# Final FFN stage: the split of hidden scaling between the Scalar and Vector engines, and the residual and output store done in pairs of row tiles

A Trainium2 kernel in raw Bass, reviewed for correctness before it was run.

## The reference

~~~python
import numpy as np
import jax
import jax.numpy as jnp
def _softmax(x, axis=-1):
    return jax.nn.softmax(x, axis=axis)
def _gelu(x):
    return jax.nn.gelu(x, approximate=True)
def _silu(x):
    return jax.nn.silu(x)
def _sigmoid(x):
    return jax.nn.sigmoid(x)
def _layernorm(x, axis=-1, eps=1e-05):
    m = jnp.mean(x, axis=axis, keepdims=True)
    v = jnp.var(x, axis=axis, keepdims=True)
    return (x - m) / jnp.sqrt(v + eps)
def _scatter_add(tgt, idx, src, axis=0):
    return tgt.at[idx].add(src)
def _segment_sum(src, seg, n):
    return jax.ops.segment_sum(src, seg, n)
kernel_name = 'mk_flamingo_gated_d2_seqx_r4_679b9d'
def setup_inputs(seed: int=0):
    np.random.seed(seed)
    _w = jnp.asarray
    def _rec_inputs():
        import jax
        import jax.numpy as jnp
        _rk = jax.random.key(seed)
        x = 7.22e-05 + 1 * jax.random.normal(jax.random.fold_in(_rk, 1), (4, 1024, 256), jnp.float32)
        _lenS = 1024 - jax.random.randint(jax.random.fold_in(_rk, 7), (4,), 0, max(1, 1024 // 4) + 1, jnp.int32)
        _lenS2 = 77 - jax.random.randint(jax.random.fold_in(_rk, 8), (4,), 0, max(1, 77 // 4) + 1, jnp.int32)
        _ctx_768P = jax.random.normal(jax.random.fold_in(_rk, 11), (4, 16, 192), jnp.float32)
        _ctx_768c = jax.random.dirichlet(jax.random.fold_in(_rk, 511), 0.3 * jnp.ones((16,), jnp.float32), (4, 77))
        _ctx_768t = jnp.einsum('bsk,bkd->bsd', _ctx_768c, _ctx_768P)
        _ctx_768t = _ctx_768t * jax.lax.rsqrt(jnp.mean(jnp.square(_ctx_768t)) + 1e-12) * 0.953939
        ctx_768 = -0.000191848 + 0.999787 * (_ctx_768t + 0.3 * jax.random.normal(jax.random.fold_in(_rk, 611), (4, 77, 192), jnp.float32))
        _g = jax.random.normal(jax.random.fold_in(_rk, 9001), (2, 2), jnp.float32)
        _g = jnp.sign(_g) * jnp.maximum(jnp.abs(_g), 1.0) + (_g == 0) * 1.0
        g_xattn = _g[0]
        g_ffn = _g[1]
        return (x, ctx_768, g_xattn, g_ffn)
    x, ctx_768, g_xattn, g_ffn = _rec_inputs()
    def _L0_xattn_setup():
        import jax, jax.numpy as jnp
        import numpy as np
        NUM_HEADS = 16
        CLAMP = 10000.0
        key = jax.random.key(seed)
        ks = jax.random.split(key, 8)
        B, Nq, Nkv, Cq, Ckv = (4, 512, 512, 256, 192)
        s_q = 1.0 / np.sqrt(Cq)
        s_kv = 1.0 / np.sqrt(Ckv)
        return {'query': jax.random.normal(ks[0], (B, Nq, Cq), jnp.float32), 'key_value': jax.random.normal(ks[1], (B, Nkv, Ckv), jnp.float32), 'Wq': jax.random.normal(ks[2], (Cq, Cq), jnp.float32) * s_q, 'bq': jnp.zeros((Cq,), jnp.float32), 'Wk': jax.random.normal(ks[3], (Ckv, Cq), jnp.float32) * s_kv, 'bk': jnp.zeros((Cq,), jnp.float32), 'Wv': jax.random.normal(ks[4], (Ckv, Cq), jnp.float32) * s_kv, 'bv': jnp.zeros((Cq,), jnp.float32), 'Wo': jax.random.normal(ks[5], (Cq, Cq), jnp.float32) * s_q, 'bo': jnp.zeros((Cq,), jnp.float32)}
    _L0_xattn_all = _L0_xattn_setup()
    _L0_xattn_in = {k: v for k, v in _L0_xattn_all.items() if k in ('Wq', 'bq', 'Wk', 'bk', 'Wv', 'bv', 'Wo', 'bo')}
    del _L0_xattn_all
    def _L0_ffn_setup():
        import jax, jax.numpy as jnp
        import numpy as np
        TOP_K = 2
        key = jax.random.key(seed)
        ks = jax.random.split(key, 6)
        B, L, D, E, F = (2, 512, 256, 8, 1024)
        x = jax.random.normal(ks[0], (B, L, D), dtype=jnp.float32)
        Wg = jax.random.normal(ks[1], (D, E), dtype=jnp.float32) * D ** (-0.5)
        W1 = jax.random.normal(ks[2], (E, D, F), dtype=jnp.float32) * D ** (-0.5)
        b1 = jnp.zeros((E, F), dtype=jnp.float32)
        W2 = jax.random.normal(ks[3], (E, F, D), dtype=jnp.float32) * F ** (-0.5)
        b2 = jnp.zeros((E, D), dtype=jnp.float32)
        return {'x': x, 'Wg': Wg, 'W1': W1, 'b1': b1, 'W2': W2, 'b2': b2}
    _L0_ffn_all = _L0_ffn_setup()
    _L0_ffn_in = {k: v for k, v in _L0_ffn_all.items() if k in ('Wg', 'W1', 'b1', 'W2', 'b2')}
    del _L0_ffn_all
    def _L1_xattn_setup():
        import jax, jax.numpy as jnp
        import numpy as np
        NUM_HEADS = 16
        HEAD_DIM = 64
        INNER = NUM_HEADS * HEAD_DIM
        QUERY_DIM = 256
        CONTEXT_DIM = 192
        SCALE = HEAD_DIM ** (-0.5)
        key = jax.random.key(seed)
        ks = jax.random.split(key, 6)
        B, NQ, NKV = (8, 256, 512)
        query = jax.random.normal(ks[0], (B, NQ, QUERY_DIM), dtype=jnp.float32)
        context = jax.random.normal(ks[1], (B, NKV, CONTEXT_DIM), dtype=jnp.float32)
        w_q = jax.random.normal(ks[2], (QUERY_DIM, INNER), dtype=jnp.float32) * QUERY_DIM ** (-0.5)
        w_kv = jax.random.normal(ks[3], (CONTEXT_DIM, 2 * INNER), dtype=jnp.float32) * CONTEXT_DIM ** (-0.5)
        w_out = jax.random.normal(ks[4], (INNER, QUERY_DIM), dtype=jnp.float32) * INNER ** (-0.5)
        b_out = jax.random.normal(ks[5], (QUERY_DIM,), dtype=jnp.float32) * 0.01
        return {'query': query, 'context': context, 'w_q': w_q, 'w_kv': w_kv, 'w_out': w_out, 'b_out': b_out}
    _L1_xattn_all = _L1_xattn_setup()
    _L1_xattn_in = {k: v for k, v in _L1_xattn_all.items() if k in ('w_q', 'w_kv', 'w_out', 'b_out')}
    del _L1_xattn_all
    def _L1_ffn_setup():
        import jax, jax.numpy as jnp
        import numpy as np
        def _ste(w, w_q):
            return w + jax.lax.stop_gradient(w_q - w)
        def quantize_w8_per(w, axis):
            amax = jnp.clip(jnp.max(jnp.abs(w), axis=axis, keepdims=True), 1e-08, None)
            scale = 127.0 / amax
            w_q = jnp.clip(jnp.round(w * scale), -128.0, 127.0) / scale
            return _ste(w, w_q)
        def quantize_a16(x):
            amax = jnp.clip(jnp.max(jnp.abs(x)), 1e-08, None)
            scale = 32767.0 / amax
            x_q = jnp.clip(jnp.round(x * scale), -32768.0, 32767.0) / scale
            return _ste(x, x_q)
        key = jax.random.key(seed)
        k1, k2, k3 = jax.random.split(key, 3)
        d_model, d_ff = (256, 1024)
        x = jax.random.normal(k1, (4, 512, d_model), dtype=jnp.float32)
        W_in = jax.random.normal(k2, (d_model, d_ff), dtype=jnp.float32) / np.sqrt(d_model)
        b_in = jnp.zeros((d_ff,), dtype=jnp.float32)
        W_out = jax.random.normal(k3, (d_ff, d_model), dtype=jnp.float32) / np.sqrt(d_ff)
        b_out = jnp.zeros((d_model,), dtype=jnp.float32)
        return {'x': x, 'W_in': W_in, 'b_in': b_in, 'W_out': W_out, 'b_out': b_out}
    _L1_ffn_all = _L1_ffn_setup()
    _L1_ffn_in = {k: v for k, v in _L1_ffn_all.items() if k in ('W_in', 'b_in', 'W_out', 'b_out')}
    del _L1_ffn_all
    return {'x': x, 'ctx_768': ctx_768, 'g_xattn': g_xattn, 'g_ffn': g_ffn, 'L0_xattn_Wq': _L0_xattn_in['Wq'], 'L0_xattn_bq': _L0_xattn_in['bq'], 'L0_xattn_Wk': _L0_xattn_in['Wk'], 'L0_xattn_bk': _L0_xattn_in['bk'], 'L0_xattn_Wv': _L0_xattn_in['Wv'], 'L0_xattn_bv': _L0_xattn_in['bv'], 'L0_xattn_Wo': _L0_xattn_in['Wo'], 'L0_xattn_bo': _L0_xattn_in['bo'], 'L0_ffn_Wg': _L0_ffn_in['Wg'], 'L0_ffn_W1': _L0_ffn_in['W1'], 'L0_ffn_b1': _L0_ffn_in['b1'], 'L0_ffn_W2': _L0_ffn_in['W2'], 'L0_ffn_b2': _L0_ffn_in['b2'], 'L1_xattn_w_q': _L1_xattn_in['w_q'], 'L1_xattn_w_kv': _L1_xattn_in['w_kv'], 'L1_xattn_w_out': _L1_xattn_in['w_out'], 'L1_xattn_b_out': _L1_xattn_in['b_out'], 'L1_ffn_W_in': _L1_ffn_in['W_in'], 'L1_ffn_b_in': _L1_ffn_in['b_in'], 'L1_ffn_W_out': _L1_ffn_in['W_out'], 'L1_ffn_b_out': _L1_ffn_in['b_out']}
def reference(x, ctx_768, g_xattn, g_ffn, L0_xattn_Wq, L0_xattn_bq, L0_xattn_Wk, L0_xattn_bk, L0_xattn_Wv, L0_xattn_bv, L0_xattn_Wo, L0_xattn_bo, L0_ffn_Wg, L0_ffn_W1, L0_ffn_b1, L0_ffn_W2, L0_ffn_b2, L1_xattn_w_q, L1_xattn_w_kv, L1_xattn_w_out, L1_xattn_b_out, L1_ffn_W_in, L1_ffn_b_in, L1_ffn_W_out, L1_ffn_b_out):
    import jax
    import jax.numpy as jnp
    def _L0_xattn_ref(query, key_value, Wq, bq, Wk, bk, Wv, bv, Wo, bo):
        import jax, jax.numpy as jnp
        import numpy as np
        NUM_HEADS = 16
        CLAMP = 10000.0
        B, Nq, Cq = query.shape
        Nkv = key_value.shape[1]
        H = NUM_HEADS
        D = Cq // H
        scale = D ** (-0.5)
        q = (query @ Wq + bq).reshape(B, Nq, H, D).transpose(0, 2, 1, 3)
        k = (key_value @ Wk + bk).reshape(B, Nkv, H, D).transpose(0, 2, 1, 3)
        v = (key_value @ Wv + bv).reshape(B, Nkv, H, D).transpose(0, 2, 1, 3)
        attn = jnp.einsum('bhqd,bhkd->bhqk', q, k) * scale
        attn = jnp.clip(attn, -CLAMP, CLAMP)
        attn = jax.nn.softmax(attn, axis=-1)
        attn = jnp.where(jnp.any(jnp.isnan(attn)), jnp.asarray(1.0 / Nkv, attn.dtype), attn)
        x = jnp.einsum('bhqk,bhkd->bqhd', attn, v).reshape(B, Nq, Cq)
        return x @ Wo + bo
    def _L0_ffn_ref(x, Wg, W1, b1, W2, b2):
        import jax, jax.numpy as jnp
        import numpy as np
        TOP_K = 2
        b, l, d = x.shape
        E = Wg.shape[1]
        xt = x.reshape(b * l, d)
        N = xt.shape[0]
        S = jax.nn.sigmoid(xt @ Wg)
        G, I = jax.lax.top_k(S, TOP_K)
        h = jax.nn.gelu(jnp.einsum('nd,edf->enf', xt, W1) + b1[:, None, :])
        y = jnp.einsum('enf,efd->end', h, W2) + b2[:, None, :]
        combine = jnp.zeros((N, E), dtype=x.dtype).at[jnp.arange(N)[:, None], I].add(G)
        out = jnp.einsum('ne,end->nd', combine, y)
        return out.reshape(b, l, d)
    def _L1_xattn_ref(query, context, w_q, w_kv, w_out, b_out):
        import jax, jax.numpy as jnp
        import numpy as np
        NUM_HEADS = 16
        HEAD_DIM = 64
        INNER = NUM_HEADS * HEAD_DIM
        QUERY_DIM = 256
        CONTEXT_DIM = 192
        SCALE = HEAD_DIM ** (-0.5)
        B, NQ, _ = query.shape
        NKV = context.shape[1]
        q = query @ w_q
        kv = context @ w_kv
        k, v = jnp.split(kv, 2, axis=-1)
        q = q.reshape(B, NQ, NUM_HEADS, HEAD_DIM).transpose(0, 2, 1, 3)
        k = k.reshape(B, NKV, NUM_HEADS, HEAD_DIM).transpose(0, 2, 1, 3)
        v = v.reshape(B, NKV, NUM_HEADS, HEAD_DIM).transpose(0, 2, 1, 3)
        scores = jnp.einsum('bhqd,bhkd->bhqk', q, k) * SCALE
        attn = jax.nn.softmax(scores, axis=-1)
        out = jnp.einsum('bhqk,bhkd->bhqd', attn, v)
        out = out.transpose(0, 2, 1, 3).reshape(B, NQ, INNER)
        return out @ w_out + b_out
    def _L1_ffn_ref(x, W_in, b_in, W_out, b_out):
        import jax, jax.numpy as jnp
        import numpy as np
        def _ste(w, w_q):
            return w + jax.lax.stop_gradient(w_q - w)
        def quantize_w8_per(w, axis):
            amax = jnp.clip(jnp.max(jnp.abs(w), axis=axis, keepdims=True), 1e-08, None)
            scale = 127.0 / amax
            w_q = jnp.clip(jnp.round(w * scale), -128.0, 127.0) / scale
            return _ste(w, w_q)
        def quantize_a16(x):
            amax = jnp.clip(jnp.max(jnp.abs(x)), 1e-08, None)
            scale = 32767.0 / amax
            x_q = jnp.clip(jnp.round(x * scale), -32768.0, 32767.0) / scale
            return _ste(x, x_q)
        W_in_sim = quantize_w8_per(W_in, axis=0)
        W_out_sim = quantize_w8_per(W_out, axis=1)
        x_sim = quantize_a16(x)
        hidden = jax.nn.gelu(x_sim @ W_in_sim + b_in, approximate=False)
        hidden_sim = quantize_a16(hidden)
        out = hidden_sim @ W_out_sim + b_out
        return out
    x = x + jnp.tanh(g_xattn[0]) * _L0_xattn_ref(_layernorm(x, axis=-1), ctx_768, L0_xattn_Wq, L0_xattn_bq, L0_xattn_Wk, L0_xattn_bk, L0_xattn_Wv, L0_xattn_bv, L0_xattn_Wo, L0_xattn_bo)
    x = x + jnp.tanh(g_ffn[0]) * _L0_ffn_ref(_layernorm(x, axis=-1), L0_ffn_Wg, L0_ffn_W1, L0_ffn_b1, L0_ffn_W2, L0_ffn_b2)
    x = x + jnp.tanh(g_xattn[1]) * _L1_xattn_ref(_layernorm(x, axis=-1), ctx_768, L1_xattn_w_q, L1_xattn_w_kv, L1_xattn_w_out, L1_xattn_b_out)
    x = x + jnp.tanh(g_ffn[1]) * _L1_ffn_ref(_layernorm(x, axis=-1), L1_ffn_W_in, L1_ffn_b_in, L1_ffn_W_out, L1_ffn_b_out)
    return x
_drawn_inputs = setup_inputs
def setup_inputs(seed=0):
    import zlib
    import numpy as np
    out = dict(_drawn_inputs(seed))
    spreads = {'g_ffn': (-1.0, 0.2),
     'L0_xattn_bq': (0.0, 0.1),
     'L0_xattn_bk': (0.0, 0.8),
     'L0_xattn_bv': (0.0, 0.1),
     'L0_xattn_bo': (0.0, 0.1),
     'L0_ffn_b1': (0.0, 0.1),
     'L0_ffn_b2': (0.0, 0.1),
     'L1_ffn_b_in': (0.0, 0.1),
     'L1_ffn_b_out': (0.0, 0.1)}
    factors = {'L1_xattn_b_out': 7.419}
    for name, (base, spread) in spreads.items():
        noise = np.random.default_rng([zlib.crc32(name.encode()), seed]).standard_normal(out[name].shape)
        drawn = base * np.exp(spread * noise) if base else spread * noise
        out[name] = jnp.asarray(drawn.astype(out[name].dtype))
    for name, factor in factors.items():
        out[name] = (out[name] * factor).astype(out[name].dtype)
    return out
~~~

## The kernel before

This version passed the check below.

Parts that the change does not touch are left out, as marked.

~~~python
from contextlib import ExitStack
import concourse.bass as bass
from concourse import mybir
F32 = mybir.dt.float32
BF16 = mybir.dt.bfloat16
I32 = mybir.dt.int32
I16 = mybir.dt.int16
U32 = mybir.dt.uint32
ALU = mybir.AluOpType
ACT = mybir.ActivationFunctionType
AX = mybir.AxisListType.X
RMAX = bass.bass_isa.ReduceOp.max
P = 128
B, N, D = 4, 1024, 256
KEYS, DC = 77, 192
TILES = B * N // P
TPB = N // P
KD = D // P
HEADS = 16
ROWS = HEADS * KEYS
RCH = -(-ROWS // P)
CTX_K = [(0, P), (P, DC - P)]
REPS = 3
HPB = 6
SB = [(j * HPB, min(HEADS, (j + 1) * HPB)) for j in range(-(-HEADS // HPB))]
E, F, TOPK = 8, 1024, 2
FCH = F // P
SLOT_T = 256
SUB = SLOT_T // P
NST = (B * N * TOPK + E * (SLOT_T - 1)) // SLOT_T
NSUB = NST * SUB
EPS = 1e-5
CLAMP = 10000.0
MAGIC = 1.5 * 2.0 ** 23
# ... lines 35 to 40 left out
class Mem:
    def __init__(self, nc, ctx, sems, tag):
        self.nc, self.ctx, self.sems, self.tag = nc, ctx, sems, tag
    def sb(self, name, shape, dt=F32):
        return self.ctx.enter_context(self.nc.sbuf_tensor(f"{self.tag}_{name}", shape, dt))
    def ps(self, name, shape, dt=F32):
        return self.ctx.enter_context(self.nc.psum_tensor(f"{self.tag}_{name}", shape, dt))
    def sem(self, name):
        self.sems.append(self.nc.alloc_semaphore(name=f"{self.tag}_{name}"))
# ... lines 50 to 68 left out
def prologue(nc, io, C):
    with ExitStack() as ctx:
# ... lines 71 to 102 left out
        def _(dve):
            dve.memset(C.ctxT[DC - P:DC - P + 1, 1, :, :], 1.0).then_inc(ones_row, 1)
            for b in range(B):
                dve.wait_ge(turned, 2 * (b + 1))
                for k, (at, n) in enumerate(CTX_K):
                    dve.tensor_copy(C.ctxT[0:n, k, b, :], ps[0:n, b % 2, k * KEYS:(k + 1) * KEYS]).then_inc(copied, 1)
            dve.wait_ge(copied, 2 * B)
            dve.wait_ge(ones_row, 1)
        @block.scalar
        def _(act):
            act.wait_ge(loaded, 48)
            act.activation(C.gate[:, :], g_row[:, :], ACT.Tanh).then_inc(tanh_done, 1)
            act.wait_ge(tanh_done, 1)
def attention(nc, C, x_in, x_out, w, gate_col, split, v_dram):
# ... lines 117 to 121 left out
    NSB = len(SB)
# ... lines 123 to 125 left out
    RING, SKEW, NZ = 8, 3, 3
    with ExitStack() as ctx:
# ... lines 128 to 176 left out
        N_WEIGHTS = 5
# ... lines 178 to 236 left out
        def _(pool):
# ... lines 238 to 264 left out
            def slot(T, t, b):
# ... lines 266 to 268 left out
                if has(T):
                    pool.wait_ge(s["xn_done"], T + 1)
                    pool.tensor_tensor(x[:, t, :], x[:, t, :], gbo[:, :], ALU.add).then_inc(s["xb_done"], 1)
                    pool.wait_ge(s["hi_done"], 2 * T + 1)
                    w1, w2 = split["w1s"], split["w2s"]
# ... lines 274 to 446 left out
        def _(dve):
# ... lines 448 to 451 left out
            def ln_mean(T, u):
                dve.bn_aggr(mv[:, u, :], stats[:, u, :]).then_inc(s["mean_done"], 1)
                dve.wait_ge(s["mean_done"], T + 1)
                dve.tensor_scalar(veps[:, u:u + 1], mv[:, u, 1:2], EPS, None, ALU.add).then_inc(s["veps_done"], 1)
            def ln(T, u, r):
                dve.wait_ge(s["rstd_done"], T + 1)
# ... lines 458 to 484 left out
            def sums(T, v):
                dve.wait_ge(s["exp_done"], T + 1)
                dve.tensor_reduce(ssum[:, :], z[:, T % NZ, :].rearrange("p (h k) -> p h k", k=KEYS), AX,
                                  ALU.add).then_inc(s["sum_done"], 1)
                dve.wait_ge(s["sum_done"], T + 1)
                wait(dve, s["norm_done"], T - 1)
# ... lines 491 to 497 left out
            def slot(T, t, b):
# ... lines 499 to 511 left out
                if has(T - SKEW):
# ... lines 513 to 518 left out
                    dve.scalar_tensor_tensor(out=xo[:, v, :], in0=ps_o, scalar=C.gate[:, gate_col:gate_col + 1],
                                             in1=x[:, (t - SKEW) % RING, :], op0=ALU.mult,
                                             op1=ALU.add).then_inc(s["xo_done"], 1)
                if has(T):
                    for j, (h0, h1) in enumerate(SB):
# ... lines 524 to 543 left out
def routing(nc, C, x1_dram, xn_dram, wg, w, folded):
    CH = 4
    NCH = TILES // CH
    PAIRS = TILES // 2
    RI = 4
    NRI = TILES // RI
    NF = 4
    QUADS = TILES // 4
    PAIRS_H = HEADS // 2
    RING_H = PAIRS_H // 2
    LATE = PAIRS_H - RING_H
    PK = 2 * KEYS
# ... lines 556 to 563 left out
    with ExitStack() as ctx:
# ... lines 565 to 638 left out
        W_LOADS = 3
# ... lines 640 to 939 left out
        def _(dve):
            def statistics(b):
# ... lines 942 to 950 left out
                dve.tensor_scalar(veps[:, b * CH:(b + 1) * CH], mv[:, b * CH:(b + 1) * CH, 1], EPS, None,
                                  ALU.add).then_inc(s["veps_done"], 1)
            dve.memset(wg_sb[:, :, :], 0.0).then_inc(s["wg_zero"], 1)
            statistics(0)
            for b in range(NCH):
# ... lines 956 to 958 left out
                for t in range(CH):
                    T = b * CH + t
# ... lines 961 to 971 left out
            dve.wait_ge(s["const_step"], 8)
            link(dve.tensor_scalar(big[0][:, :, :], sig[:, :, :], 1.0, None, ALU.add))
            link(dve.reciprocal(sig[:, :, :], big[0][:, :, :]))
            for c in range(TOPK):
# ... lines 976 to 980 left out
                if c == 0:
                    link(dve.scalar_tensor_tensor(out=sig[:, :, :], in0=hot[:, c, :, :], scalar=-4.0, in1=sig[:, :, :],
                                                  op0=ALU.mult, op1=ALU.add))
            link(dve.tensor_tensor(both[:, :, :], hot[:, 0, :, :], hot[:, 1, :, :], ALU.add))
            dve.wait_ge(s["step"], steps[0])
            dve.tensor_scalar(C.top[:, :, :], top[:, :, :], C.gate[:, 2:3], None, ALU.mult).then_inc(s["both_done"], 1)
            dve.wait_ge(s["counted"], 1)
            link(dve.tensor_copy(run_n[0][:, :, :], ps_n[:, 1, :].rearrange("p (t e) -> p e t", e=E)))
            cur, d = 0, 1
            while d < TILES:
                link(dve.tensor_copy(run_n[1 - cur][:, :, 0:d], run_n[cur][:, :, 0:d]))
                link(dve.tensor_tensor(run_n[1 - cur][:, :, d:TILES], run_n[cur][:, :, d:TILES],
                                       run_n[cur][:, :, 0:TILES - d], ALU.add))
                cur, d = 1 - cur, 2 * d
            link(dve.tensor_scalar(tiles_i[:, :], run_n[cur][:, :, TILES - 1], float(SLOT_T - 1), None, ALU.add))
            link(dve.tensor_scalar(tiles_i[:, :], tiles_i[:, :], SLOT_T.bit_length() - 1, None, ALU.arith_shift_right))
            link(dve.tensor_copy(tiles_f[:, :], tiles_i[:, :]))
            link(dve.tensor_copy(ends[0][:, :], tiles_f[:, :]))
            ec, d = 0, 1
            while d < E:
                link(dve.tensor_copy(ends[1 - ec][:, 0:d], ends[ec][:, 0:d]))
                link(dve.tensor_tensor(ends[1 - ec][:, d:E], ends[ec][:, d:E], ends[ec][:, 0:E - d], ALU.add))
                ec, d = 1 - ec, 2 * d
            link(dve.tensor_tensor(starts[:, :], ends[ec][:, :], tiles_f[:, :], ALU.subtract))
            link(dve.tensor_tensor(run_n[1 - cur][:, :, :], run_n[cur][:, :, :],
                                   ps_n[:, 1, :].rearrange("p (t e) -> p e t", e=E), ALU.subtract))
            link(dve.tensor_tensor(big[0][:, :, :], run_n[1 - cur][:, :, :].rearrange("p e t -> p t e"),
                                   ps_n[:, 0, :].rearrange("p (t e) -> p t e", e=E), ALU.add))
            link(dve.scalar_tensor_tensor(out=big[1][:, :, :], in0=starts[:, :].unsqueeze(1).broadcast_to((P, TILES, E)),
                                          scalar=float(SLOT_T), in1=big[0][:, :, :], op0=ALU.mult, op1=ALU.add))
            for c in range(TOPK):
                link(dve.tensor_tensor(big[0][:, :, :], big[1][:, :, :], hot[:, c, :, :], ALU.mult))
                link(dve.tensor_reduce(slot_f[:, c, :], big[0][:, :, :], AX, ALU.add))
            link(dve.tensor_copy(C.slots[:, :, :], slot_f[:, :, :]))
            link(dve.tensor_scalar(part_i[:, 0, :, :], C.slots[:, :, :], P.bit_length() - 1, None, ALU.arith_shift_right))
# ... lines 1016 to 1018 left out
            link(dve.tensor_tensor(past[:, :, :], ends[ec][:, :].unsqueeze(1).broadcast_to((P, NST, E)),
                                   over(iota[:, 0:NST], E), ALU.is_le))
            link(dve.tensor_reduce(expert_f[:, :], past[:, :, :], AX, ALU.add))
            link(dve.tensor_scalar(C.expert[:, :], expert_f[:, :], float(E - 1), None, ALU.min))
            def one_hots(q, v):
# ... lines 1024 to 1032 left out
            link(dve.tensor_scalar(tile_first[:, :], ps_inv[:, NSUB:2 * NSUB], float(P), None, ALU.mult))
            link(dve.tensor_tensor(C.token_of[:, :], ps_inv[:, 0:NSUB], tile_first[:, :], ALU.add))
def experts(nc, C, xn_dram, y_dram, split, b1, b2, w_in, w_out, folded):
    HB = FCH // 2
    COLS = B * KD * ROWS
    PIECES = 28
    PW = 2 * COLS // PIECES
    WROWS = ((0, 3), (3, 6), (6, 8))
    AMAX0 = 0
    COLS_IN = 2 * P
# ... lines 1043 to 1045 left out
    WHALVES = 2 * KD
    JOBS = IN0 + WHALVES
    WIN = 3 * D
    with ExitStack() as ctx:
# ... lines 1050 to 1070 left out
        w_scale = m.sb("w_scale", [P, 2, FCH])
        ps_x = m.ps("ps_x", [P, 2, 512])
        ps_h = m.ps("ps_h", [P, HB, 512])
        ps_y = m.ps("ps_y", [P, SUB, 512])
        names = ("bias_in", "b2_in", "b1_turned", "b1_done", "b1_now_done", "w1_now_done", "turned_x", "xhi_done",
                 "xlo_done", "h_done", "gelu_done", "hhi_done", "hlo_done", "y_done", "y_low", "y_sum",
                 "w_turned", "job_high", "job_done", "w_step", "scale_out", "scale_in")
        s = {n: m.sem(n) for n in names}
        gathered = [[m.sem(f"gathered{v}_{u}") for u in range(SUB)] for v in range(2)]
        stored = [m.sem(f"stored{u}") for u in range(SUB)]
        job_loaded = [m.sem(f"job_loaded{i}") for i in range(2)]
        job_stored = [m.sem(f"job_stored{i}") for i in range(2)]
        C.slots_stored = stored
        for sem in stored:
            C.sems.remove(sem)
        block = ctx.enter_context(nc.Block())
# ... lines 1087 to 1095 left out
        def _(sp):
# ... lines 1097 to 1148 left out
            def step(j, v, n):
# ... lines 1150 to 1153 left out
                if has(j - 1):
                    for u in range(SUB):
                        sp.wait_ge(s["y_sum"], (j - 1) * SUB + u + 1)
                        sp.dma_start(y_dram[bass.ds((j - 1) * SLOT_T + u * P, P), :], y[:, u, :]).then_inc(stored[u], 16)
            run(sp, step)
            for u in range(SUB):
                sp.wait_ge(stored[u], 16 * NST)
            for i in range(2):
                sp.wait_ge(job_stored[i], outputs_before(JOBS + (JOBS + i) % 2))
# ... lines 1163 to 1180 left out
        def _(pe):
# ... lines 1182 to 1211 left out
            def second(j, v, e):
                for u in range(SUB):
                    wait(pe, s["y_sum"], SUB * (j - 1) + u + 1)
                    slots = slice(u * P, (u + 1) * P)
                    for f in range(FCH):
                        if u == 0 and f % 2 == 0:
                            pe.wait_ge(s["hhi_done"], HB * j + f // 2 + 1)
                        pe.matmul(ps_y[:, u, :], hhi[:, v, f, slots],
                                  w2s[:, bass.ds(e * FCH + f, 1), 0:2 * D].rearrange("p o f -> p (o f)"),
                                  start=(f == 0), stop=False)
                    for f in range(FCH):
                        if u == 0 and f % 2 == 0:
                            pe.wait_ge(s["hlo_done"], HB * j + f // 2 + 1)
                        mm = pe.matmul(ps_y[:, u, 0:D], hlo[:, v, f, slots],
                                       w2s[:, bass.ds(e * FCH + f, 1), 0:D].rearrange("p o f -> p (o f)"),
                                       start=False, stop=(f == FCH - 1))
                    mm.then_inc(s["y_done"], 1)
            pe.wait_ge(s["bias_in"], 16)
            pe.transpose(ps_y[:, 0, 0:E * FCH], b1_rows[:, :], C.ident[0:E * FCH, 0:E * FCH]).then_inc(s["b1_turned"], 1)
            pe.wait_ge(s["b1_done"], 1)
            def step(j, v, n):
                if isinstance(j, int) and j == 0:
                    turn_x(0, 0, 0)
                if has(j):
# ... lines 1236 to 1244 left out
        def _(act):
# ... lines 1246 to 1251 left out
            def step(j, v, n):
                if isinstance(j, int) and j == 0:
                    high_x(0, 0)
                if has(j):
                    act.wait_ge(s["b1_now_done"], j + 1)
                    wait(act, s["y_done"], SUB * (j - 1))
                    for i in range(HB):
                        act.wait_ge(s["h_done"], HB * j + i + 1)
# ... lines 1260 to 1276 left out
        def _(dve):
# ... lines 1278 to 1307 left out
            def job(n, v, turn):
# ... lines 1309 to 1320 left out
                elif n < IN0:
# ... lines 1322 to 1326 left out
                    for f in range(f0, f1):
                        part = job_in[:, v, (f - f0) * D:(f - f0 + 1) * D]
                        ins = dve.tensor_scalar(part, part, w_scale[:, 1, f:f + 1], MAGIC, ALU.mult, ALU.add)
                    link(ins)
                    if n == IN0 - 1:
                        link(dve.reciprocal(C.wo_step[:, :], w_scale[:, 1, :]))
                    integers(n, v, (f1 - f0) * D)
                elif n < JOBS:
# ... lines 1335 to 1338 left out
                    link(dve.tensor_tensor(part, part, in_scales[:, at:at + F // 2], ALU.mult))
                    link(dve.tensor_scalar(part, part, MAGIC, None, ALU.add))
                    integers(n, v, F // 2)
            def step(j, v, n):
                if isinstance(j, int) and j == 0:
                    weights(0, 0, expert(0))
                    low_x(0, 0)
                if has(j + 1):
                    weights(j + 1, 1 - v, expert(j + 1))
                if has(j):
                    for i in range(HB):
                        dve.wait_ge(s["hhi_done"], HB * j + i + 1)
                        if i == 0:
                            wait(dve, s["y_done"], SUB * (j - 1))
                        dve.tensor_tensor(hlo[:, v, 2 * i:2 * i + 2, :].rearrange("p f t -> p (f t)"),
                                          h[:, 2 * i:2 * i + 2, :].rearrange("p f t -> p (f t)"),
# ... lines 1355 to 1358 left out
                if has(j - 1):
# ... lines 1360 to 1362 left out
                    for u in range(SUB):
                        dve.wait_ge(s["y_done"], SUB * (j - 1) + u + 1)
                        dve.tensor_tensor(yb[:, u, :], ps_y[:, u, D:2 * D],
                                          b2_all[:, bass.ds(e, 1), :].rearrange("p o d -> p (o d)"),
                                          ALU.add).then_inc(s["y_low"], 1)
                        dve.wait_ge(s["y_low"], SUB * (j - 1) + u + 1)
                        if has(j - 2):
                            dve.wait_ge(stored[u], 16 * (j - 1))
                        dve.tensor_tensor(y[:, u, :], ps_y[:, u, 0:D], yb[:, u, :], ALU.add).then_inc(s["y_sum"], 1)
                job(j, v, n)
            run(dve, step)
def folded_attention(nc, C, x1_dram, y_dram, x_out, folded, bo, gate_col, b_next, gate_next, b_in):
    RING, GR, LAST, AHEAD = 8, 4, 4, 4
    NSB = len(SB)
    with ExitStack() as ctx:
# ... lines 1378 to 1401 left out
        xob = m.sb("xob", [P, 2, D])
        ps_sc = m.ps("ps_sc", [P, NSB, 512])
        ps_x = m.ps("ps_x", [P, 512])
        ps_p = m.ps("ps_p", [P, 3, 512])
        ps_o = m.ps("ps_o", [P, 512])
        bias_in, gbo_done = m.sem("bias_in"), m.sem("gbo_done")
        x_loaded = [m.sem(f"x_loaded{i}") for i in range(RING)]
# ... lines 1409 to 1425 left out
        def _(sp):
# ... lines 1427 to 1453 left out
            def slot(T, t, b):
# ... lines 1455 to 1457 left out
                if has(T + AHEAD):
                    load(T + AHEAD, (t + AHEAD) % RING)
                if t == 4 and b < B - 1:
                    wait(sp, s["scores_done"], NSB * b * TPB)
                    load_keys(b + 1)
                    wait(sp, s["o_done"], b * TPB)
                    load_values(b + 1)
                if t == 4 and b == B - 1:
                    load_ffn()
            run(sp, slot)
# ... lines 1468 to 1471 left out
        def _(pool):
# ... lines 1473 to 1490 left out
            for i, col in enumerate((gate_col, gate_next)):
                pool.tensor_scalar(gbo[:, i, :], gbo[:, i, :], C.gate[:, col:col + 1], None, ALU.mult).then_inc(gbo_done, 1)
            pool.wait_ge(gbo_done, 2)
            def slot(T, t, b):
# ... lines 1495 to 1500 left out
                if has(T):
                    pool.wait_ge(s["xn_done"], T + 1)
                    pool.tensor_tensor(x[:, t, :], x[:, t, :], gbo[:, 0, :], ALU.add).then_inc(s["xb_done"], 1)
                if has(T + 3):
                    gather(T + 3, (t + 3) % GR, b * (TPB // GR) + (t + 3) // GR)
                if has(T + 2):
                    power(T + 2, t % 2)
                if has(T - 3):
# ... lines 1509 to 1513 left out
                    if has(T - 5):
                        turn = b if t >= 3 else b - 1
                        pool.wait_ge(x_stored[v], 16 * (turn * (TPB // 2) + (t - 3) % TPB // 2))
                    pool.tensor_tensor(xob[:, v, :], xo[:, v, :], gbo[:, 1, :], ALU.add).then_inc(s["xob_done"], 1)
            run(pool, slot)
        @block.tensor
        def _(pe):
# ... lines 1521 to 1527 left out
            def slot(T, t, b):
# ... lines 1529 to 1553 left out
                if has(T - 2):
# ... lines 1555 to 1558 left out
                    for j, c0, c1, n in full:
                        if c0 < RCH - 1:
                            pe.wait_ge(s["plo_done"], 3 * (T - 2) + j + 1)
                        for c in range(c0, c1):
                            for pp, hl in ((phi, 0), (phi, 1), (plo, 0)):
                                last = c == RCH - 1 and pp is plo
                                mm = pe.matmul(ps_o[:, 0:D], pp[0:n, c, :], v_now[0:n, bv % 2, hl, c, :],
                                               start=(c == 0 and pp is phi and hl == 0), stop=last)
                    mm.then_inc(s["o_done"], 1)
            run(pe, slot)
# ... lines 1569 to 1605 left out
        def _(dve):
            def x2_first(T, r, turn):
# ... lines 1608 to 1611 left out
                dve.scalar_tensor_tensor(out=x[:, r, :], in0=yg[:, g, 0, :], scalar=C.top[:, 0, bass.ds(T, 1)],
                                         in1=x[:, r, :], op0=ALU.mult, op1=ALU.add).then_inc(s["half_done"], 1)
            def x2_second(T, r):
                dve.wait_ge(s["half_done"], T + 1)
                dve.scalar_tensor_tensor(out=x[:, r, :], in0=yg[:, r % GR, 1, :], scalar=C.top[:, 1, bass.ds(T, 1)],
                                         in1=x[:, r, :], op0=ALU.mult, op1=ALU.add).then_inc(s["x2_done"], 1)
            def ln_stats(T, u, r):
                dve.wait_ge(s["x2_done"], T + 1)
                dve.bn_stats(stats[:, u, :], x[:, r, :]).then_inc(s["stats_done"], 1)
                dve.wait_ge(s["stats_done"], T + 1)
            def ln_mean(T, u):
                dve.bn_aggr(mv[:, u, :], stats[:, u, :]).then_inc(s["mean_done"], 1)
                dve.wait_ge(s["mean_done"], T + 1)
                dve.tensor_scalar(veps[:, u:u + 1], mv[:, u, 1:2], EPS, None, ALU.add).then_inc(s["veps_done"], 1)
            def ln(T, u, r):
                dve.wait_ge(s["rstd_done"], T + 1)
# ... lines 1628 to 1642 left out
            def slot(T, t, b):
# ... lines 1644 to 1646 left out
                if has(T - 3):
                    dve.wait_ge(s["o_done"], T - 2)
                    dve.wait_ge(s["xb_done"], T - 2)
                    wait(dve, s["xob_done"], T - 4)
                    dve.scalar_tensor_tensor(out=xo[:, v, :], in0=ps_o[:, 0:D], scalar=C.gate[:, gate_col:gate_col + 1],
                                             in1=x[:, (t - 3) % RING, :], op0=ALU.mult,
                                             op1=ALU.add).then_inc(s["xo_done"], 1)
                if has(T + 1):
                    ln(T + 1, (t + 1) % 2, (t + 1) % RING)
# ... lines 1656 to 1691 left out
                if has(T - 3):
                    dve.wait_ge(s["omean_done"], T - 2)
                    dve.tensor_scalar(veps_o[:, v:v + 1], mv_o[:, v, 1:2], EPS, None, ALU.add).then_inc(s["oveps_done"], 1)
                if has(T + 1):
                    low_x(T + 1, (t + 1) % 2)
# ... lines 1697 to 1712 left out
def ffn(nc, C, x3_dram, out_dram):
    G = 4
    NG = TILES // G
    GT = G * P
    with ExitStack() as octx:
# ... lines 1718 to 1731 left out
        with ExitStack() as ctx:
# ... lines 1733 to 1740 left out
            xr = m.sb("xr", [P, 2, 2, 2, D])
            xhi = m.sb("xhi", [P, 2, KD, GT], BF16)
            xlo = m.sb("xlo", [P, 2, KD, GT], BF16)
            ps_x = m.ps("ps_x", [P, 2, 2, 512])
            ps_h = m.ps("ps_h", [P, 4, 512])
            names = ("amax1_done", "amax_turned", "one_done", "row_done", "all_done", "step", "scaled", "rounded", "turned", "hi_done", "lo_done", "h_done", "gelu_done",
                     "amax_done")
# ... lines 1748 to 1760 left out
            def _(dve):
# ... lines 1762 to 1771 left out
                def integers(g, v):
                    for p in range(2):
                        pair = xn[:, bass.ds((g * 2 + p) * 2, 2), :]
                        dve.tensor_scalar(pair, pair, x_scale[:, 0:1], MAGIC, ALU.mult, ALU.add).then_inc(s["scaled"], 1)
                    for p in range(2):
                        dve.wait_ge(s["scaled"], g * 2 + p + 1)
# ... lines 1778 to 1788 left out
                def step(g, v):
# ... lines 1790 to 1793 left out
                    if has(g - 1):
                        for f in range(FCH):
                            dve.wait_ge(s["gelu_done"], (g - 1) * FCH + f + 1)
                            dve.tensor_reduce(amax[:, bass.ds(g - 1, 1), f:f + 1].rearrange("p o f -> p (o f)"),
                                              hid[:, f, bass.ds((g - 1) * GT, GT)], AX, ALU.max,
                                              apply_absolute_value=True).then_inc(s["amax_done"], 1)
                run(dve, step)
# ... lines 1801 to 1814 left out
                    if has(g):
                        for p in range(2):
                            pe.wait_ge(s["rounded"], g * 2 + p + 1)
                            wait(pe, s["lo_done"], g * 2 + p - 3)
                            for k in range(KD):
                                for r in range(2):
                                    mm = pe.transpose(ps_x[:, v, p, (2 * k + r) * P:(2 * k + r + 1) * P],
                                                      xr[:, v, p, r, k * P:(k + 1) * P], C.ident[:, :])
                            mm.then_inc(s["turned"], 1)
                    if has(g - 1):
                        pe.wait_ge(s["lo_done"], g * 2)
                        for f in range(FCH):
                            wait(pe, s["gelu_done"], (g - 1) * FCH + f - 3)
                            part = [(k, xx) for k in range(KD) for xx in (xhi, xlo)]
                            for i, (k, xx) in enumerate(part):
                                mm = pe.matmul(ps_h[:, f % 4, :], C.wi_q[:, k, f * P:(f + 1) * P], xx[:, 1 - v, k, :],
                                               start=(i == 0), stop=(i == len(part) - 1))
                            mm.then_inc(s["h_done"], 1)
                largest(0)
                run(pe, step)
                pe.wait_ge(s["gelu_done"], NG * FCH)
                largest(1)
            @block.scalar
            def _(act):
                def step(g, v):
                    if has(g):
                        wait(act, s["h_done"], (g - 1) * FCH)
                        for p in range(2):
                            act.wait_ge(s["turned"], g * 2 + p + 1)
                            act.activation(xhi[:, v, :, p * 2 * P:(p + 1) * 2 * P],
                                           ps_x[:, v, p, :].rearrange("p (k t) -> p k t", k=KD), ACT.Copy).then_inc(s["hi_done"], 1)
                    if has(g - 1):
                        for f in range(FCH):
                            act.wait_ge(s["h_done"], (g - 1) * FCH + f + 1)
                            act.activation(hid[:, f, bass.ds((g - 1) * GT, GT)], ps_h[:, f % 4, :], ACT.Gelu,
                                           bias=C.b_in[:, f:f + 1], scale=in_step[:, f:f + 1]).then_inc(s["gelu_done"], 1)
                act.wait_ge(s["step"], 5)
                run(act, step)
        with ExitStack() as ctx:
            m = Mem(nc, ctx, C.sems, "f3")
            x = C.xn4[:, 0:2 * G, :].rearrange("p (v r) d -> p v r d", v=2)
            y = C.xn4[:, 2 * G:4 * G, :].rearrange("p (v r) d -> p v r d", v=2)
            hhi = m.sb("hhi", [P, 2, FCH, GT], BF16)
            hlo = m.sb("hlo", [P, 2, FCH, GT], BF16)
            magic = m.sb("magic", [P, 1])
            DVE_F = 2
            ACT_PARTS = ((DVE_F, 5), (5, FCH))
            ps = m.ps("ps", [P, 2, G, 512])
            names = ("magic_set", "scaled_act", "scaled_dve", "hi_done", "lo_done", "o_done", "y_done")
            s = {n: m.sem(n) for n in names}
            x_in = [m.sem(f"x_in{i}") for i in range(2)]
            stored = [[m.sem(f"stored{v}_{r}") for r in range(G)] for v in range(2)]
            block = ctx.enter_context(nc.Block())
            x3_v = x3_dram.rearrange("(g r p) d -> g p r d", r=G, p=P)
            def run(eng, step):
                for g in range(NG + 1):
                    step(g, g % 2, g // 2)
            def has(g):
                return 0 <= g < NG
            def group(g, f0, f1):
                return hid[:, f0:f1, g * GT:(g + 1) * GT]
            def hidden(g, f):
                return hid[:, f, g * GT:(g + 1) * GT]
            def integer(g, f):
                return hidden(g, f).bitcast(I16).rearrange("p (t o) -> p t o", o=2)[:, :, 0]
            @block.sync
            def _(sp):
                def load(g, v):
                    sp.dma_start(x[:, v, :, :], x3_v[g]).then_inc(x_in[v], 16)
                load(0, 0)
                load(1, 1)
                def step(g, v, n):
                    if has(g - 1):
                        for r in range(G):
                            sp.wait_ge(s["y_done"], (g - 1) * G + r + 1)
                            sp.dma_start(out_dram[(g - 1) * GT + r * P:(g - 1) * GT + (r + 1) * P, :], y[:, 1 - v, r, :]).then_inc(stored[1 - v][r], 16)
                        if has(g + 1):
                            load(g + 1, 1 - v)
                run(sp, step)
                for v in range(2):
                    for r in range(G):
                        sp.wait_ge(stored[v][r], 16 * NG // 2)
            @block.scalar
            def _(act):
                def scale(g, i):
                    part = group(g, *ACT_PARTS[i])
                    act.activation(part, part, ACT.Identity, bias=magic[:, 0:1],
                                   scale=h_scale[:, 0:1]).then_inc(s["scaled_act"], 1)
                def high(g, v, f):
                    if f < DVE_F:
                        act.wait_ge(s["scaled_dve"], g + 1)
                    else:
                        act.wait_ge(s["scaled_act"], len(ACT_PARTS) * g + (1 if f < ACT_PARTS[0][1] else 2))
                    if f == 0 and has(g - 2):
                        act.wait_ge(s["o_done"], g - 1)
                    act.activation(hhi[:, v, f, :], integer(g, f), ACT.Copy,
                                   scale=out_step[:, f:f + 1]).then_inc(s["hi_done"], 1)
                act.wait_ge(s["magic_set"], 1)
                scale(0, 0)
                def step(g, v, n):
                    if not has(g):
                        return
                    for f in range(FCH):
                        if g == 0 and f == 2:
                            scale(0, 1)
                        high(g, v, f)
                        if has(g + 1) and f == 2:
                            scale(g + 1, 0)
                        if has(g + 1) and f == 5:
                            scale(g + 1, 1)
                run(act, step)
            @block.vector
            def _(dve):
                def scale(g):
                    part = group(g, 0, DVE_F)
                    dve.tensor_scalar(part, part, h_scale[:, 0:1], MAGIC, ALU.mult, ALU.add).then_inc(s["scaled_dve"], 1)
                def low(g, v, f):
                    dve.wait_ge(s["hi_done"], g * FCH + f + 1)
                    if f == 0 and has(g - 2):
                        dve.wait_ge(s["o_done"], g - 1)
                    dve.scalar_tensor_tensor(out=hlo[:, v, f, :], in0=integer(g, f), scalar=out_step[:, f:f + 1],
                                             in1=hhi[:, v, f, :], op0=ALU.mult, op1=ALU.subtract).then_inc(s["lo_done"], 1)
                def residual(g, w, r, n):
                    if r == 0:
                        dve.wait_ge(s["o_done"], g + 1)
                        dve.wait_ge(x_in[w], 16 * n)
                    if has(g - 2):
                        dve.wait_ge(stored[w][r], 16 * (n - 1))
                    dve.scalar_tensor_tensor(out=y[:, w, r, :], in0=ps[:, w, r, 0:D], scalar=C.gate[:, 3:4],
                                             in1=x[:, w, r, :], op0=ALU.mult, op1=ALU.add).then_inc(s["y_done"], 1)
                dve.memset(magic[:, :], MAGIC).then_inc(s["magic_set"], 1)
                scale(0)
                def step(g, v, n):
                    for f in range(FCH):
                        if has(g):
                            low(g, v, f)
                            if has(g + 1) and f == 5:
                                scale(g + 1)
                        if has(g - 1) and 2 <= f < 2 + G:
                            residual(g - 1, 1 - v, f - 2, n + v)
                run(dve, step)
            @block.tensor
            def _(pe):
                def step(g, v, n):
                    if not has(g):
                        return
                    for f in range(FCH):
                        pe.wait_ge(s["hi_done"], g * FCH + f + 1)
                        for r in range(G):
                            if f == 0 and has(g - 2):
                                pe.wait_ge(s["y_done"], (g - 2) * G + r + 1)
                            pe.matmul(ps[:, v, r, 0:D], hhi[:, v, f, r * P:(r + 1) * P], C.wo_q[:, f, :],
                                      start=(f == 0), stop=False)
                        pe.wait_ge(s["lo_done"], g * FCH + f + 1)
                        for r in range(G):
                            mm = pe.matmul(ps[:, v, r, 0:D], hlo[:, v, f, r * P:(r + 1) * P], C.wo_q[:, f, :],
                                           start=False, stop=(f == FCH - 1))
                    mm.then_inc(s["o_done"], 1)
                run(pe, step)
class Consts:
    pass
def program(nc, io, out):
    x1_dram, x3_dram, xn_dram = (nc.dram_tensor(n, (B * N, D), F32).ap() for n in ("x1", "x3", "xn2"))
    y_dram = nc.dram_tensor("y_slots", (NSUB * P, D), F32).ap()
    cols = B * KD * ROWS
    folded = {n: nc.dram_tensor(f"fold_{n}", (P, cols), F32).ap() for n in ("k32", "v32")}
    folded.update({n: nc.dram_tensor(f"fold_{n}", (P, cols), BF16).ap() for n in ("khi", "klo", "vhi", "vlo")})
    folded.update({n: nc.dram_tensor(f"fold_{n}", (P, KD * F), BF16).ap() for n in ("wi_q", "wo_q")})
    folded["scales"] = nc.dram_tensor("fold_scales", (F,), F32).ap()
    v_dram = nc.dram_tensor("v_heads", (B, ROWS, D // HEADS), F32).ap()
    x_dram = io["x"].rearrange("b n d -> (b n) d")
    out_dram = out.rearrange("b n d -> (b n) d")
    with ExitStack() as ctx:
        C = Consts()
        C.sems = []
        m = Mem(nc, ctx, C.sems, "all")
        C.ident = m.sb("ident", [P, P])
        C.ones = m.sb("ones", [P, P])
        C.half = m.sb("half", [P, TPB])
        C.gate = m.sb("gate", [P, 4])
        C.ctxT = m.sb("ctxT", [P, 2, B, KEYS])
        C.top = m.sb("top", [P, TOPK, TILES])
        C.slots = m.sb("slots", [P, TOPK, TILES], I32)
        C.expert = m.sb("expert", [P, NST], I32)
        C.token_of = m.sb("token_of", [P, NSUB], I32)
        C.wi_step = m.sb("wi_step", [P, FCH])
        C.wo_step = m.sb("wo_step", [P, FCH])
        prologue(nc, io, C)
        with ExitStack() as moe:
            mm = Mem(nc, moe, C.sems, "moe")
            split = {"w1": io["L0_ffn_W1"], "w2": io["L0_ffn_W2"],
                     "w1s": mm.sb("w1s", [P, E * KD, 2, F], BF16), "w2s": mm.sb("w2s", [P, E * FCH, 2 * D], BF16)}
            w0 = {"wq": io["L0_xattn_Wq"], "bq": io["L0_xattn_bq"], "wk": io["L0_xattn_Wk"], "bk": io["L0_xattn_bk"],
                  "wv": io["L0_xattn_Wv"], "bv": io["L0_xattn_bv"], "wo": io["L0_xattn_Wo"], "bo": io["L0_xattn_bo"]}
            attention(nc, C, x_dram, x1_dram, w0, 0, split, v_dram)
            w1 = {"wq": io["L1_xattn_w_q"], "wkv": io["L1_xattn_w_kv"], "wo": io["L1_xattn_w_out"]}
# ... lines 2011 to 2019 left out
        folded_attention(nc, C, x1_dram, y_dram, x3_dram, folded, io["L1_xattn_b_out"], 1, io["L1_ffn_b_out"], 3,
                         io["L1_ffn_b_in"])
        ffn(nc, C, x3_dram, out_dram)
_INS = ["x", "ctx_768", "g_xattn", "g_ffn", "L0_xattn_Wq", "L0_xattn_bq", "L0_xattn_Wk", "L0_xattn_bk", "L0_xattn_Wv",
        "L0_xattn_bv", "L0_xattn_Wo", "L0_xattn_bo", "L0_ffn_Wg", "L0_ffn_W1", "L0_ffn_b1", "L0_ffn_W2", "L0_ffn_b2",
        "L1_xattn_w_q", "L1_xattn_w_kv", "L1_xattn_w_out", "L1_xattn_b_out", "L1_ffn_W_in", "L1_ffn_b_in", "L1_ffn_W_out",
        "L1_ffn_b_out"]
def kernel(**inputs):
# ... lines 2028 to 2033 left out
    for name in _INS:
        a = _np.ascontiguousarray(inputs[name])
        arrays[f"in_{name}_dram"] = a
        io[name] = nc.dram_tensor(f"in_{name}_dram", a.shape, _mybir.dt.from_np(a.dtype), kind="ExternalInput").ap()
    out = nc.dram_tensor("out_0_dram", (B, N, D), F32, kind="ExternalOutput").ap()
# ... lines 2039 to 2042 left out
~~~

## The change

The second half of `ffn` quantises the hidden activations, multiplies them by the output weights and adds the gated result to the residual. The change moves one more hidden chunk of scaling from ScalarE to VectorE (`DVE_F = 3`) and shifts the ScalarE parts to match. It also handles two row tiles per residual instruction and per output DMA, which halves the VectorE instructions, the stores and the `y_done` increments. The aim is less fixed cost per instruction and a better balance between the two engines.

~~~diff
--- before.py
+++ after.py
@@ -1856,17 +1856,18 @@
             y = C.xn4[:, 2 * G:4 * G, :].rearrange("p (v r) d -> p v r d", v=2)
             hhi = m.sb("hhi", [P, 2, FCH, GT], BF16)
             hlo = m.sb("hlo", [P, 2, FCH, GT], BF16)
             magic = m.sb("magic", [P, 1])
-            DVE_F = 2
-            ACT_PARTS = ((DVE_F, 5), (5, FCH))
+            DVE_F = 3
+            ACT_PARTS = ((DVE_F, 6), (6, FCH))
             ps = m.ps("ps", [P, 2, G, 512])
             names = ("magic_set", "scaled_act", "scaled_dve", "hi_done", "lo_done", "o_done", "y_done")
             s = {n: m.sem(n) for n in names}
             x_in = [m.sem(f"x_in{i}") for i in range(2)]
-            stored = [[m.sem(f"stored{v}_{r}") for r in range(G)] for v in range(2)]
+            stored = [[m.sem(f"stored{v}_{r}") for r in range(2)] for v in range(2)]
             block = ctx.enter_context(nc.Block())
             x3_v = x3_dram.rearrange("(g r p) d -> g p r d", r=G, p=P)
+            out_v = out_dram.rearrange("(g r p) d -> g p r d", r=G, p=P)
             def run(eng, step):
                 for g in range(NG + 1):
                     step(g, g % 2, g // 2)
             def has(g):
@@ -1884,16 +1885,16 @@
                 load(0, 0)
                 load(1, 1)
                 def step(g, v, n):
                     if has(g - 1):
-                        for r in range(G):
-                            sp.wait_ge(s["y_done"], (g - 1) * G + r + 1)
-                            sp.dma_start(out_dram[(g - 1) * GT + r * P:(g - 1) * GT + (r + 1) * P, :], y[:, 1 - v, r, :]).then_inc(stored[1 - v][r], 16)
+                        for r in range(0, G, 2):
+                            sp.wait_ge(s["y_done"], (g - 1) * 2 + r // 2 + 1)
+                            sp.dma_start(out_v[g - 1, :, r:r + 2, :], y[:, 1 - v, r:r + 2, :]).then_inc(stored[1 - v][r // 2], 16)
                         if has(g + 1):
                             load(g + 1, 1 - v)
                 run(sp, step)
                 for v in range(2):
-                    for r in range(G):
+                    for r in range(2):
                         sp.wait_ge(stored[v][r], 16 * NG // 2)
             @block.scalar
             def _(act):
                 def scale(g, i):
@@ -1914,9 +1915,9 @@
                 def step(g, v, n):
                     if not has(g):
                         return
                     for f in range(FCH):
-                        if g == 0 and f == 2:
+                        if g == 0 and f == 3:
                             scale(0, 1)
                         high(g, v, f)
                         if has(g + 1) and f == 2:
                             scale(g + 1, 0)
@@ -1938,20 +1939,20 @@
                     if r == 0:
                         dve.wait_ge(s["o_done"], g + 1)
                         dve.wait_ge(x_in[w], 16 * n)
                     if has(g - 2):
-                        dve.wait_ge(stored[w][r], 16 * (n - 1))
-                    dve.scalar_tensor_tensor(out=y[:, w, r, :], in0=ps[:, w, r, 0:D], scalar=C.gate[:, 3:4],
-                                             in1=x[:, w, r, :], op0=ALU.mult, op1=ALU.add).then_inc(s["y_done"], 1)
+                        dve.wait_ge(stored[w][r // 2], 16 * (n - 1))
+                    dve.scalar_tensor_tensor(out=y[:, w, r:r + 2, :], in0=ps[:, w, r:r + 2, 0:D], scalar=C.gate[:, 3:4],
+                                             in1=x[:, w, r:r + 2, :], op0=ALU.mult, op1=ALU.add).then_inc(s["y_done"], 1)
                 dve.memset(magic[:, :], MAGIC).then_inc(s["magic_set"], 1)
                 scale(0)
                 def step(g, v, n):
                     for f in range(FCH):
                         if has(g):
                             low(g, v, f)
                             if has(g + 1) and f == 5:
                                 scale(g + 1)
-                        if has(g - 1) and 2 <= f < 2 + G:
+                        if has(g - 1) and f in (2, 4):
                             residual(g - 1, 1 - v, f - 2, n + v)
                 run(dve, step)
             @block.tensor
             def _(pe):
@@ -1961,9 +1962,9 @@
                     for f in range(FCH):
                         pe.wait_ge(s["hi_done"], g * FCH + f + 1)
                         for r in range(G):
                             if f == 0 and has(g - 2):
-                                pe.wait_ge(s["y_done"], (g - 2) * G + r + 1)
+                                pe.wait_ge(s["y_done"], (g - 2) * 2 + r // 2 + 1)
                             pe.matmul(ps[:, v, r, 0:D], hhi[:, v, f, r * P:(r + 1) * P], C.wo_q[:, f, :],
                                       start=(f == 0), stop=False)
                         pe.wait_ge(s["lo_done"], g * FCH + f + 1)
                         for r in range(G):
~~~

## The check

The check is the build for the chip, then a run in the instruction-level simulator with its race detector on. The run must end, and the outputs must be finite and agree with the reference within bounds. The ways it can end:

A. it passes
B. a data race: two accesses to the same memory (SBUF, PSUM or DRAM) that nothing orders, a PSUM bank conflict among them
C. a semaphore race: a wait that different increments can meet, or an increment or clear that is not ordered with a wait and can change what the wait sees
D. deadlock or hang: instructions wait on each other for ever, whether the build finds the cycle, the simulator stops, or the run times out
E. NaN or inf turns up in an output or on the way
F. wrong values: finite, but they differ from the reference by more than the check allows
G. a read of memory that was never written or still holds another tile's data, or an access out of bounds
H. the build refuses the kernel: no space, an operand or instruction that the hardware rules do not allow, or a check of the builder such as low-precision accumulation
I. the chip stops the program with an error

## The review, before the run

The constants are NG = 8 groups, G = 4 row tiles, FCH = 8 chunks and GT = 512.

**`hid`, scaled in place and guarded by `scaled_act` (least trusted).** `high` waits for `len(ACT_PARTS) * g + (1 if f < ACT_PARTS[0][1] else 2)`. That formula assumes the increments arrive in the order (0,0), (0,1), (1,0), (1,1).

Before the change, `scale(0, 1)` was issued at f == 2 ahead of `high`, and `scale(1, 0)` at f == 2 after `high`, so the order held. Now `scale(0, 1)` waits for `f == 3`, while `if has(g + 1) and f == 2: scale(g + 1, 0)` stays where it was.

The ScalarE stream for g = 0 becomes:
- `scale(0,0)` makes the count 1, then `high` runs for f = 0, 1, 2.
- `scale(1,0)` makes it 2.
- `scale(0,1)` makes it 3, then `high` runs for f = 3, 4, 5.
- `scale(1,1)` makes it 4, then `high` runs for f = 6, 7.

`high(0,0,6)` and `high(0,0,7)` read `hid[:, 6:8, 0:512]`, which `scale(0,1)` writes. They wait for 2, which is now `scale(1,0)`, an instruction issued before the needed one. The producer's increment is number 3.

No other wait closes the gap. `high` for f = 3 to 5 waits for 1, the `scaled_dve` wait concerns chunks 0 to 2, and the `o_done` wait starts at g = 2. Only program order on ScalarE remains.

This kernel does not treat program order as enough for a same-engine read after write. It waits on its own `scaled_act`, and elsewhere on `y_low` and `mean_done`. The Trainium skill page on VectorE likewise says that AWS's compiler treats a same-engine read after write as needing a semaphore. In practice the four intervening activations probably leave the values correct, so a strict detector would report this before any wrong number appears.

Later groups are safe. For g = 1 the waits are 3 and 4, and count 3 includes `scale(1,0)`. From there the order is regular up to 16.

**`low` on VectorE.** It waits for `hi_done`, so it follows `high`, which completes after `scale(0,1)` on the same engine. Safe.

**`scaled_dve`.** There is one increment per group over chunks 0 to 2, and `high` for f < 3 waits for g + 1. Safe.

**`y_done`.** There are two increments per group, 16 in all. SP waits for `(g - 1) * 2 + r // 2 + 1`. PE waits for `(g - 2) * 2 + r // 2 + 1`, so tiles 0 and 1 wait for the first pair and 2 and 3 for the second. Safe.

**PSUM `ps`.** Each (v, r) is one bank, eight in all. The residual reads two banks of parity w while PE writes the other parity. PE returns to w only after `y_done`. One instruction reading two banks is allowed.

**`y` and `stored`.** There is one semaphore per parity and pair, reused only after `stored[w][r // 2] >= 16 * (n - 1)`. Each ends at 64, which matches `16 * NG // 2`.

**`x`.** `load(g + 1, 1 - v)` follows both `y_done` waits of group g - 1, so no residual read is still in flight.

**Residual calls.** `f in (2, 4)` gives r = 0 and 2, covering all four tiles. The `o_done` and `x_in` waits at r == 0 also cover r = 2. The value n + v gives the right load count for both parities.

**Shapes.** `out_v[g - 1, :, r:r + 2, :]` is [128, 2, 256], as is the `y` slice. The row is g·512 + r·128 + p, as before. `in0` has row step 512 and `in1` row step 256, both ordinary two-dimensional free patterns.

**Deadlock.** Every wait names an earlier group or an earlier instruction, and the misplaced wait is too low rather than too high.

**Numerics and space.** The arithmetic is unchanged except that chunk 2 is now scaled on VectorE instead of ScalarE, there are fewer semaphores and no new tiles.

The remaining doubt is whether the detector credits ScalarE's program order, or credits increments already seen above the awaited value.

Chances: A 0.24, B 0.66, C 0.04, D 0.01, E 0.01, F 0.02, G 0.01, H 0.01, I 0.00

Forecast: B.

## The result

The version failed with a data race.

~~~text
RaceCondition: Single-core race (core 0)
READ(ffn_hid) without proper synchronization with prior op WRITE(ffn_hid) which is Activation instruction #1816, but this READ is only synchronized with Activation instructions through #1815.
Prior Instruction I-24175 : ACT Activation out=[dt.float32@ffn_hid_set+24576:[[32768, 128], [4096, 2], [1, 512]]] in=[dt.float32@ffn_hid_set+24576:[[32768, 128], [4096, 2], [1, 512]], dt.float32@f3_magic_set:[[1, 128], [1, 1]], dt.float32@ffn_h_scale_set:[[2, 128], [1, 1]], 0] func=ActivationFunctionType.Identity  update:S[f3_scaled_act]++1
Current Instruction I-24184 : ACT Activation wait:S[f3_scaled_act]>=2 out=[dt.bfloat16@f3_hhi_set+3072:[[8192, 128], [1, 512]]] in=[dt.int16@ffn_hid_set+49152:[[65536, 128], [2, 512]], 0, dt.float32@ffn_out_step_set+6:[[8, 128], [1, 1]], 0] func=ActivationFunctionType.Copy  update:S[f3_hi_done]++1
~~~

## The repair

A later version passed the same check. Against the failing version:

~~~diff
--- before.py
+++ after.py
@@ -1910,19 +1910,19 @@
                         act.wait_ge(s["o_done"], g - 1)
                     act.activation(hhi[:, v, f, :], integer(g, f), ACT.Copy,
                                    scale=out_step[:, f:f + 1]).then_inc(s["hi_done"], 1)
                 act.wait_ge(s["magic_set"], 1)
                 scale(0, 0)
                 def step(g, v, n):
                     if not has(g):
                         return
                     for f in range(FCH):
-                        if g == 0 and f == 3:
+                        if g == 0 and f == 2:
                             scale(0, 1)
                         high(g, v, f)
                         if has(g + 1) and f == 2:
                             scale(g + 1, 0)
                         if has(g + 1) and f == 5:
                             scale(g + 1, 1)
                 run(act, step)
             @block.vector
             def _(dve):
~~~

## Why

**The fault.** Every ScalarE scaling instruction adds 1 to the shared semaphore `scaled_act`. `high` picks its threshold by arithmetic: `len(ACT_PARTS) * g + (1 if f < ACT_PARTS[0][1] else 2)`. For group 0, chunks 6 and 7, that is 2. The formula holds only if the second increment comes from `scale(0, 1)`, which writes `hid[:, 6:8, 0:512]`.

The change moved the call to `if g == 0 and f == 3:` and left `if has(g + 1) and f == 2:` with `scale(g + 1, 0)` in place. ScalarE's instructions for g = 0 are then:

| Instruction | `scaled_act` after it |
|---|---|
| `scale(0, 0)` | 1 |
| `high` f = 0, 1, 2 | 1 |
| `scale(1, 0)` | 2 |
| `scale(0, 1)` | 3 |
| `high` f = 3, 4, 5 | 3 |
| `scale(1, 1)` | 4 |
| `high` f = 6, 7 | 4 |

`high(0, 0, 6)` waits for 2, so its wait covers ScalarE only up to `scale(1, 0)`. Its producer is the next instruction, with increment 3.

**The message agrees.**
- The prior write is an Identity activation at `ffn_hid_set+24576`. With 4096 fp32 elements per chunk, 24576 is chunk 6, and `[4096, 2], [1, 512]` is two chunks of group 0. That is `scale(0, 1)`.
- The read is at 49152 in int16 elements, which is fp32 element 24576, the same place. It uses `ffn_out_step_set+6`, writes `f3_hhi_set+3072` (6 × 512) and carries `wait:S[f3_scaled_act]>=2`. That is `high(0, 0, 6)`.
- The read is synchronised "through #1815" while the write is #1816. The table puts `scale(1, 0)` directly before `scale(0, 1)`.

Both instructions run on ScalarE, so the detector did not accept program order on one engine as ordering a write before a read.

**Why later groups escape.** For g = 1 the thresholds are 3 and 4. Count 3 already includes `scale(1, 0)`, one increment early, and count 4 is `scale(1, 1)`. From g = 1 on, the two scalings of group g + 1 are issued in order at f = 2 and f = 5, so the order is regular again.

**The repair.** One line changes: `if g == 0 and f == 3:` becomes `if g == 0 and f == 2:`. That test stands before `high(g, v, f)` in the loop body, and `scale(g + 1, 0)` stands after it. At f = 2 the order is now `scale(0, 1)`, `high(0, 0, 2)`, `scale(1, 0)`, so increment 2 belongs to `scale(0, 1)` once more. The wait for 2 then covers the data that `high` reads, so the line cures the fault and does not merely silence the check.

The rest of the change stays as it was in the version that passed: `DVE_F = 3`, the new `ACT_PARTS`, the paired residual, the paired stores, and the smaller counts for `y_done` and `stored`. None of these caused the failure.

**Not settled.** The output shown holds one report, so it does not show whether `high(0, 0, 7)`, which has the same wait, would also be reported. It does not show whether any value was wrong either.

## On a chip

No run shown settles whether a chip would give wrong values. The Trainium skill's page "VectorE: DVE Perf Modes" reports stale same-engine reads between consecutive instructions with no semaphore, and reports that one intervening VectorE instruction removes them. Here four activations lie between the write and the read on ScalarE, so harm looks unlikely, though that case is not measured on ScalarE.

## The review in hindsight

The forecast was B, and the reported pair is the one the review named: `scale(0,1)` writing chunks 6 and 7 of group 0, and `high(0,0,6)` waiting for 2. The deciding step was to write out the ScalarE stream with the running count beside it, ending in "The producer's increment is number 3." It also closed the escape route by noting that only program order was left and that the kernel elsewhere waits on its own engine's semaphores. The run answered its remaining doubt for this pair: the detector gave no credit for ScalarE's program order, nor for increments above the awaited value.

One line is briefly argued. `low` was called safe because `high` "completes after `scale(0,1)` on the same engine". That rests on in-order completion on ScalarE, which is a different ground from program order alone: `low` does wait, and the increment it waits for comes from an instruction after the write. The message fits this, since it counts synchronisation "through" an instruction.

## What to carry to other kernels

When several call sites increment one semaphore and the waits use a formula, the formula encodes the order in which those calls are issued. After moving any of the calls, write out the engine's instruction stream with the running count, above all for the first trip, where prologue work meets work issued ahead for the next group. Check that each awaited number cannot be reached before the increment of the instruction that wrote the data, even when writer and reader share an engine, because the detector here did not accept program order.
